# Pacing of the embedding gathers on the GpSimd queue in a raw-Bass recommender kernel

A Trainium2 kernel in raw Bass, reviewed for correctness before it was run.

## The reference

~~~python
import numpy as np
import jax
import jax.numpy as jnp
def _softmax(x, axis=-1):
    return jax.nn.softmax(x, axis=axis)
def _gelu(x):
    return jax.nn.gelu(x, approximate=True)
def _silu(x):
    return jax.nn.silu(x)
def _sigmoid(x):
    return jax.nn.sigmoid(x)
def _layernorm(x, axis=-1, eps=1e-05):
    m = jnp.mean(x, axis=axis, keepdims=True)
    v = jnp.var(x, axis=axis, keepdims=True)
    return (x - m) / jnp.sqrt(v + eps)
def _scatter_add(tgt, idx, src, axis=0):
    return tgt.at[idx].add(src)
def _segment_sum(src, seg, n):
    return jax.ops.segment_sum(src, seg, n)
kernel_name = 'mk_rec_standalone_d1_rec_r8_79e6eb'
def setup_inputs(seed: int=0):
    np.random.seed(seed)
    _w = jnp.asarray
    def _rec_inputs():
        import jax
        import jax.numpy as jnp
        _rk = jax.random.key(seed)
        r_x = jax.random.randint(jax.random.fold_in(_rk, 1), (1024, 32), 0, 1000, jnp.int32)
        return r_x
    r_x = _rec_inputs()
    def _L0_rec_setup():
        import jax, jax.numpy as jnp
        import numpy as np
        F = 32
        V = 1000
        D = 64
        B = 1024
        P = F * (F - 1) // 2
        IN = F * D + P
        H1, H2, OUT = (1024, 512, 1000)
        key = jax.random.key(seed)
        ks = jax.random.split(key, 8)
        x = jax.random.randint(ks[0], (B, F), 0, V)
        emb_tables = jax.random.normal(ks[1], (F, V, D), dtype=jnp.float32) * 0.05
        W1 = jax.random.normal(ks[2], (IN, H1), dtype=jnp.float32) * (1.0 / np.sqrt(IN))
        b1 = jnp.zeros((H1,), dtype=jnp.float32)
        W2 = jax.random.normal(ks[3], (H1, H2), dtype=jnp.float32) * (1.0 / np.sqrt(H1))
        b2 = jnp.zeros((H2,), dtype=jnp.float32)
        W3 = jax.random.normal(ks[4], (H2, OUT), dtype=jnp.float32) * (1.0 / np.sqrt(H2))
        b3 = jnp.zeros((OUT,), dtype=jnp.float32)
        return {'x': x, 'emb_tables': emb_tables, 'W1': W1, 'b1': b1, 'W2': W2, 'b2': b2, 'W3': W3, 'b3': b3}
    _L0_rec_all = _L0_rec_setup()
    _L0_rec_in = {k: v for k, v in _L0_rec_all.items() if k in ('emb_tables', 'W1', 'b1', 'W2', 'b2', 'W3', 'b3')}
    del _L0_rec_all
    return {'r_x': r_x, 'L0_rec_emb_tables': _L0_rec_in['emb_tables'], 'L0_rec_W1': _L0_rec_in['W1'], 'L0_rec_b1': _L0_rec_in['b1'], 'L0_rec_W2': _L0_rec_in['W2'], 'L0_rec_b2': _L0_rec_in['b2'], 'L0_rec_W3': _L0_rec_in['W3'], 'L0_rec_b3': _L0_rec_in['b3']}
def reference(r_x, L0_rec_emb_tables, L0_rec_W1, L0_rec_b1, L0_rec_W2, L0_rec_b2, L0_rec_W3, L0_rec_b3):
    import jax
    import jax.numpy as jnp
    def _L0_rec_ref(x, emb_tables, W1, b1, W2, b2, W3, b3):
        import jax, jax.numpy as jnp
        import numpy as np
        F = 32
        V = 1000
        D = 64
        B = 1024
        P = F * (F - 1) // 2
        IN = F * D + P
        H1, H2, OUT = (1024, 512, 1000)
        e = emb_tables[jnp.arange(F)[None, :], x]
        gram = jnp.einsum('bid,bjd->bij', e, e)
        iu, ju = jnp.triu_indices(F, k=1)
        cross = gram[:, iu, ju]
        h = jnp.concatenate([e.reshape(B, F * D), cross], axis=1)
        h = jax.nn.relu(h @ W1 + b1)
        h = jax.nn.relu(h @ W2 + b2)
        logits = h @ W3 + b3
        return jax.nn.sigmoid(logits)
    y = _L0_rec_ref(r_x, L0_rec_emb_tables, L0_rec_W1, L0_rec_b1, L0_rec_W2, L0_rec_b2, L0_rec_W3, L0_rec_b3)
    return y
_drawn_inputs = setup_inputs
def setup_inputs(seed=0):
    import zlib
    import numpy as np
    out = dict(_drawn_inputs(seed))
    spreads = {'L0_rec_b1': (0.0, 0.384), 'L0_rec_b2': (0.0, 0.312), 'L0_rec_b3': (0.0, 0.1)}
    factors = {'L0_rec_emb_tables': 5.513, 'L0_rec_W1': 5.502}
    for name, (base, spread) in spreads.items():
        noise = np.random.default_rng([zlib.crc32(name.encode()), seed]).standard_normal(out[name].shape)
        drawn = base * np.exp(spread * noise) if base else spread * noise
        out[name] = jnp.asarray(drawn.astype(out[name].dtype))
    for name, factor in factors.items():
        out[name] = (out[name] * factor).astype(out[name].dtype)
    return out
~~~

## The kernel before

This version passed the check below.

~~~python
import concourse.bass as bass
from concourse import mybir
from contextlib import ExitStack
P = 128
B, F, V, D = 1024, 32, 1000, 64
H1, H2, OUT = 1024, 512, 1000
NB = 256
BLOCKS = B // NB
BT = NB // P
KT = F * D // P
KP = KT // 2
QB = NB // 4
GROUPS = QB // 8
CROSS = 4
GROW = F + F // 2
OT = 125
RAWS = 4
RING = 4
XRING = 8
AHEAD = 3
LOADS_AHEAD = 6
def schedule():
    def emb(n, first, last):
        for k in range(first, last):
            if n == 0 and k % 2 == 0 and k // 2 + 1 < KP:
                yield ("tr", n, k // 2 + 1)
            if n > 0 and k % 2 == 1 and (k + 3) // 2 < KP:
                yield ("tr", n, (k + 3) // 2)
            yield ("emb", n, k)
    def l2(n, k):
        yield ("l2", n, k)
        if k % 2 == 1:
            yield ("h2", n, k // 2)
    def l3(n, k):
        yield ("l3", n, k)
        yield ("out", n, k)
    yield ("tr", 0, 0)
    for n in range(BLOCKS):
        if n == 0:
            yield from emb(n, 0, 13)
        else:
            yield from emb(n, 0, 2)
            for k in range(4):
                yield from l2(n - 1, k)
                yield from emb(n, k + 2, k + 3)
            yield from emb(n, 6, 7)
            yield from l3(n - 1, 0)
            yield from emb(n, 7, 9)
            yield from l3(n - 1, 1)
            yield from emb(n, 9, 13)
        yield ("gram", n)
        yield from emb(n, 13, 14)
        yield ("move", n)
        if n > 0:
            yield from l3(n - 1, 2)
        yield from emb(n, 14, 15)
        yield ("pairs", n)
        yield from emb(n, 15, 16)
        yield ("pair", n, 0)
        if n + 1 < BLOCKS:
            yield ("tr", n + 1, 0)
        yield ("pair", n, 1)
        yield ("pair", n, 2)
        if n + 1 < BLOCKS:
            yield ("tr", n + 1, 1)
        yield ("pair", n, 3)
        yield ("h1", n)
        if n > 0:
            yield from l3(n - 1, 3)
    for k in range(4):
        yield from l2(BLOCKS - 1, k)
    for k in range(4):
        yield from l3(BLOCKS - 1, k)
def recsys_kernel(nc, x, tables, w1, b1, w2, b2, w3, b3, ident_in, out):
    fp32, fp32r, i32 = mybir.dt.float32, mybir.dt.float32r, mybir.dt.int32
    ALU = mybir.AluOpType
    ACT = mybir.ActivationFunctionType
    ITEMS = list(schedule())
    STEPS = [item for item in ITEMS if item[0] in ("emb", "pair", "l2", "l3")]
    STEP = {item: u for u, item in enumerate(STEPS)}
    OUTS = [item for item in ITEMS if item[0] == "out"]
    def used_after(*item):
        return STEP[item] + 1
    def outs_before(item):
        return sum(ITEMS.index(o) < ITEMS.index(item) for o in OUTS)
    gd = nc.dram_tensor("gram_scratch", [4 * F, GROW, QB], fp32, kind="Internal").ap()
    ctx = ExitStack()
    with ctx:
        def sb(name, shape, dt):
            return ctx.enter_context(nc.sbuf_tensor(name, shape, dt))
        def pb(name, shape, dt):
            return ctx.enter_context(nc.psum_tensor(name, shape, dt))
        def sem(name):
            return ctx.enter_context(nc.semaphore(name))
        xi = sb("xi", [P, BLOCKS * BT, F], i32)
        offs = sb("offs", [P, BLOCKS * BT, F], i32)
        idx = sb("idx", [P, BLOCKS * BT, F], i32)
        ident = sb("ident", [P, P], fp32)
        b1s = sb("b1s", [P, H1 // P], fp32)
        b2s = sb("b2s", [P, H2 // P], fp32)
        b3s = sb("b3s", [OT, OUT // OT], fp32)
        warm = sb("warm", [OT, 1], fp32)
        emb = sb("emb", [P, 2, KT, BT, 2 * D], fp32)
        xhi = sb("xhi", [P, XRING, NB], fp32r)
        xlo = sb("xlo", [P, XRING, NB], fp32r)
        z = sb("z", [P, P // 4, 4, F], fp32)
        dg = sb("dg", [P, F, QB], fp32)
        gc = sb("gc", [P, 4, CROSS, QB], fp32)
        gchi = sb("gchi", [P, CROSS, NB], fp32r)
        gclo = sb("gclo", [P, CROSS, NB], fp32r)
        h1f = sb("h1f", [P, H1 // P, NB], fp32)
        h1hi = sb("h1hi", [P, H1 // P, NB], fp32r)
        h1lo = sb("h1lo", [P, H1 // P, NB], fp32r)
        h2f = sb("h2f", [P, H2 // P, NB], fp32)
        h2hi = sb("h2hi", [P, H2 // P, NB], fp32r)
        h2lo = sb("h2lo", [P, H2 // P, NB], fp32r)
        res = sb("res", [OT, 2, 2 * NB], fp32)
        wraw = sb("wraw", [P, RAWS, H1], fp32)
        whi = sb("whi", [P, RING, H1], fp32r)
        wlo = sb("wlo", [P, RING, H1], fp32r)
        h1p = pb("h1p", [P, 4, 512], fp32)
        misc = pb("misc", [P, 4, 512], fp32)
        l2p = misc[:, 2:4, :]
        s_const = sem("s_const")
        s_x = sem("s_x")
        s_offs = sem("s_offs")
        s_idx = sem("s_idx")
        s_emb = [[sem(f"s_emb{i}_{m}") for m in range(KP)] for i in range(2)]
        s_raw = [sem(f"s_raw{r}") for r in range(RAWS)]
        s_whi = sem("s_whi")
        s_wlo = sem("s_wlo")
        s_used = sem("s_used")
        s_t = sem("s_t")
        s_xlo = sem("s_xlo")
        s_zeven = sem("s_zeven")
        s_zodd = sem("s_zodd")
        s_gram = sem("s_gram")
        s_dga = sem("s_dga")
        s_dgv = sem("s_dgv")
        s_gdw = sem("s_gdw")
        s_gc = sem("s_gc")
        s_gchi = sem("s_gchi")
        s_gclo = sem("s_gclo")
        s_h1f = sem("s_h1f")
        s_h1hi = sem("s_h1hi")
        s_h1lo = sem("s_h1lo")
        s_h2f = sem("s_h2f")
        s_h2hi = sem("s_h2hi")
        s_h2lo = sem("s_h2lo")
        s_sig = sem("s_sig")
        s_out = [sem(f"s_out{j}") for j in range(2)]
        block = ctx.enter_context(nc.Block())
        def width(kind):
            return OUT if kind == "l3" else H1
        def chunk_in_dram(kind, n, k):
            if kind == "emb":
                return w1[k]
            if kind == "pair":
                return w1[KT + k]
            return w2[k] if kind == "l2" else w3[k]
        def two_tiles(m):
            return slice(2 * m % XRING, 2 * m % XRING + 2)
        def transposed(m):
            return misc[:, m % 2, :].rearrange("p (k b) -> p k b", k=2)
        def by_quad(m, odd, t):
            half = transposed(m)[D * odd:D * (odd + 1), :, P * t:P * (t + 1)]
            return half.rearrange("d k (c q) -> d c q k", c=4)
        def z_of(m, odd, t):
            at = KT * odd + 2 * m
            return z[D * t:D * (t + 1), :, :, at:at + 2].rearrange("d q c k -> d c q k")
        def gram_diagonal(g, c):
            banks = misc[F * c:F * (c + 1), 2 * (g % 2):2 * (g % 2) + 2, :]
            return banks.rearrange("p t (q j) -> p j t q", q=4)[:, F * c:F * (c + 1), :, :]
        def dg_of(g, c):
            return dg[F * c:F * (c + 1), :, :].rearrange("p j (t q) -> p j t q", t=BT)[:, :, :, 4 * g:4 * g + 4]
        @block.sync
        def _(sp):
            def load(u):
                if u >= len(STEPS):
                    return
                kind, n, k = STEPS[u]
                if u >= RAWS:
                    sp.wait_ge(s_wlo, u - RAWS + 1)
                sp.dma_start(wraw[:, u % RAWS, 0:width(kind)],
                             chunk_in_dram(kind, n, k)).then_inc(s_raw[u % RAWS], 16)
            sp.dma_start(xi[:], x).then_inc(s_x, 16)
            load(0)
            sp.dma_start(ident[:], ident_in).then_inc(s_const, 16)
            sp.dma_start(b1s[:], b1).then_inc(s_const, 16)
            sp.dma_start(b2s[:], b2).then_inc(s_const, 16)
            sp.dma_start(b3s[:], b3).then_inc(s_const, 16)
            for u in range(1, LOADS_AHEAD):
                load(u)
            for kind, n, *k in ITEMS:
                if kind in ("emb", "pair", "l2", "l3"):
                    load(STEP[kind, n, k[0]] + LOADS_AHEAD)
                if kind == "gram":
                    if n > 0:
                        sp.wait_ge(s_gc, 64 * n)
                    sp.wait_ge(s_dga, GROUPS // 2 * (n + 1))
                    sp.wait_ge(s_dgv, GROUPS // 2 * (n + 1))
                    sp.dma_start(gd[:, 0:F, :], dg[:]).then_inc(s_gdw, 16)
                    sp.dma_start(gd[:, F:GROW, :], dg[:, 0:F // 2, :]).then_inc(s_gdw, 16)
                if kind == "move":
                    sp.wait_ge(s_gdw, 32 * (n + 1))
                    if n > 0:
                        sp.wait_ge(s_gclo, n)
                    for kk in range(4):
                        src = bass.AP(tensor=gd.tensor, offset=(CROSS * kk + 1) * QB,
                                      ap=[[(GROW + 1) * QB, F], [F * GROW * QB, 4], [1, CROSS * QB]])
                        sp.dma_start(gc[F * kk:F * (kk + 1), :, :, :].rearrange("i c s q -> i c (s q)"),
                                     src).then_inc(s_gc, 16)
                if kind == "out":
                    j = k[0]
                    sp.wait_ge(s_sig, 4 * n + j + 1)
                    sp.dma_start(out.rearrange("(s p) b -> p s b", p=OT)[:, 2 * j:2 * j + 2, n * NB:(n + 1) * NB],
                                 res[:, j % 2, :].rearrange("p (s b) -> p s b", s=2)).then_inc(s_out[j % 2], 16)
            for j in range(2):
                sp.wait_ge(s_out[j], 32 * BLOCKS)
        @block.gpsimd
        def _(pool):
            nc.gpsimd.iota(offs[:], [[0, BLOCKS * BT], [V, F]], base=0, channel_multiplier=0).then_inc(s_offs, 1)
            pool.wait_ge(s_idx, 1)
            for n in range(BLOCKS):
                if n == 1:
                    pool.wait_ge(s_idx, 2)
                for m in range(KP):
                    if n >= 2:
                        pool.wait_ge(s_t, KP * (n - 2) + m + 1)
                    for k in (2 * m, 2 * m + 1):
                        for t in range(BT):
                            for f in range(2):
                                nc.gpsimd.indirect_dma_start(
                                    emb[:, n % 2, k, t, f * D:(f + 1) * D], None, tables,
                                    bass.IndirectOffsetOnAxis(
                                        ap=idx[:, BT * n + t, 2 * k + f:2 * k + f + 1], axis=0),
                                ).then_inc(s_emb[n % 2][m], 16)
        @block.scalar
        def _(act):
            act.wait_ge(s_const, 64)
            nc.scalar.activation(warm[:], b3s[:, 0:1], ACT.Sigmoid)
            def weight_hi(u):
                if u >= len(STEPS):
                    return
                w = width(STEPS[u][0])
                act.wait_ge(s_raw[u % RAWS], 16 * (u // RAWS + 1))
                if u >= RING:
                    act.wait_ge(s_used, u - RING + 1)
                nc.scalar.copy(whi[:, u % RING, 0:w], wraw[:, u % RAWS, 0:w]).then_inc(s_whi, 1)
            def transposed_hi(n, m):
                i = KP * n + m
                act.wait_ge(s_t, i + 1)
                nc.scalar.copy(xhi[:, two_tiles(m), :], transposed(m))
                for t in range(BT):
                    last = nc.scalar.copy(z_of(m, 0, t), by_quad(m, 0, t))
                last.then_inc(s_zeven, 1)
            def gram_copies(n):
                for g in range(0, GROUPS, 2):
                    act.wait_ge(s_gram, GROUPS * n + g + 1)
                    for c in range(4):
                        last = nc.scalar.copy(dg_of(g, c), gram_diagonal(g, c))
                    last.then_inc(s_dga, 1)
            def pairs_hi(n):
                act.wait_ge(s_gc, 64 * (n + 1))
                if n > 0:
                    act.wait_ge(s_used, used_after("pair", n - 1, CROSS - 1))
                nc.scalar.copy(gchi[:].rearrange("p s (t c q) -> p (s t) c q", t=BT, c=4),
                               gc[:].rearrange("p c s (t q) -> p (s t) c q", t=BT)).then_inc(s_gchi, 1)
            def h1_out(n):
                act.wait_ge(s_used, used_after("pair", n, CROSS - 1))
                if n > 0:
                    act.wait_ge(s_h1lo, 4 * n)
                for j in range(H1 // P):
                    nc.scalar.activation(h1f[:, j, :], h1p[:, j // 2, NB * (j % 2):NB * (j % 2 + 1)], ACT.Relu,
                                         bias=b1s[:, j:j + 1]).then_inc(s_h1f, 1)
            def h2_out(n, bank):
                act.wait_ge(s_used, used_after("l2", n, 2 * bank + 1))
                if n > 0:
                    act.wait_ge(s_h2lo, 2 * n)
                for i in range(2):
                    j = 2 * bank + i
                    nc.scalar.activation(h2f[:, j, :], l2p[:, bank, NB * i:NB * (i + 1)], ACT.Relu,
                                         bias=b2s[:, j:j + 1]).then_inc(s_h2f, 1)
            def outputs(n, j):
                act.wait_ge(s_used, used_after("l3", n, j))
                if 2 * n + j // 2 > 0:
                    act.wait_ge(s_out[j % 2], 16 * (2 * n + j // 2))
                for i in range(2):
                    last = nc.scalar.activation(res[:, j % 2, NB * i:NB * (i + 1)],
                                                l2p[0:OT, j % 2, NB * i:NB * (i + 1)], ACT.Sigmoid,
                                                bias=b3s[:, 2 * j + i:2 * j + i + 1])
                last.then_inc(s_sig, 1)
            for u in range(AHEAD):
                weight_hi(u)
            for kind, n, *k in ITEMS:
                if kind in ("emb", "pair", "l2", "l3"):
                    weight_hi(STEP[kind, n, k[0]] + AHEAD)
                if kind == "tr":
                    transposed_hi(n, k[0])
                if kind == "gram":
                    if n > 0:
                        act.wait_ge(s_gdw, 32 * n)
                    gram_copies(n)
                if kind == "pairs":
                    pairs_hi(n)
                if kind == "h1":
                    h1_out(n)
                if kind == "h2":
                    h2_out(n, k[0])
                if kind == "out":
                    outputs(n, k[0])
        @block.vector
        def _(dve):
            dve.wait_ge(s_x, 16)
            dve.wait_ge(s_offs, 1)
            nc.vector.tensor_tensor(idx[:, 0:BT, :], xi[:, 0:BT, :], offs[:, 0:BT, :], ALU.add).then_inc(s_idx, 1)
            nc.vector.tensor_tensor(idx[:, BT:, :], xi[:, BT:, :], offs[:, BT:, :], ALU.add).then_inc(s_idx, 1)
            def weight_lo(u):
                if u >= len(STEPS):
                    return
                w = width(STEPS[u][0])
                dve.wait_ge(s_whi, u + 1)
                nc.vector.tensor_tensor(wlo[:, u % RING, 0:w], wraw[:, u % RAWS, 0:w],
                                        whi[:, u % RING, 0:w].bitcast(fp32), ALU.subtract).then_inc(s_wlo, 1)
            def transposed_lo(n, m):
                i = KP * n + m
                dve.wait_ge(s_zeven, i + 1)
                nc.vector.tensor_tensor(xlo[:, two_tiles(m), :], transposed(m),
                                        xhi[:, two_tiles(m), :].bitcast(fp32), ALU.subtract).then_inc(s_xlo, 1)
                for t in range(BT):
                    last = nc.vector.tensor_copy(z_of(m, 1, t), by_quad(m, 1, t))
                last.then_inc(s_zodd, 1)
            def gram_copies(n):
                for g in range(1, GROUPS, 2):
                    dve.wait_ge(s_gram, GROUPS * n + g + 1)
                    for c in range(4):
                        last = nc.vector.tensor_copy(dg_of(g, c), gram_diagonal(g, c))
                    last.then_inc(s_dgv, 1)
            def pairs_lo(n):
                dve.wait_ge(s_gchi, n + 1)
                nc.vector.tensor_tensor(gclo[:].rearrange("p s (t c q) -> p (s t) c q", t=BT, c=4),
                                        gc[:].rearrange("p c s (t q) -> p (s t) c q", t=BT),
                                        gchi[:].bitcast(fp32).rearrange("p s (t c q) -> p (s t) c q", t=BT, c=4),
                                        ALU.subtract).then_inc(s_gclo, 1)
            def split(full, hi, lo, j, full_at, hi_sem, hi_at, lo_sem):
                two = slice(2 * j, 2 * j + 2)
                dve.wait_ge(*full_at)
                nc.vector.tensor_copy(hi[:, two, :], full[:, two, :]).then_inc(hi_sem, 1)
                dve.wait_ge(hi_sem, hi_at)
                nc.vector.tensor_tensor(lo[:, two, :], full[:, two, :], hi[:, two, :].bitcast(fp32),
                                        ALU.subtract).then_inc(lo_sem, 1)
            def h1_split(n):
                if n > 0:
                    dve.wait_ge(s_used, used_after("l2", n - 1, 3))
                for j in range(4):
                    split(h1f, h1hi, h1lo, j, (s_h1f, 8 * n + 2 * j + 2), s_h1hi, 4 * n + j + 1, s_h1lo)
            def h2_split(n, j):
                if n > 0:
                    dve.wait_ge(s_used, used_after("l3", n - 1, 3))
                split(h2f, h2hi, h2lo, j, (s_h2f, 4 * n + 2 * j + 2), s_h2hi, 2 * n + j + 1, s_h2lo)
            for u in range(AHEAD):
                weight_lo(u)
            for kind, n, *k in ITEMS:
                if kind in ("emb", "pair", "l2", "l3"):
                    weight_lo(STEP[kind, n, k[0]] + AHEAD)
                if kind == "tr":
                    transposed_lo(n, k[0])
                if kind == "gram":
                    if n > 0:
                        dve.wait_ge(s_gdw, 32 * n)
                    gram_copies(n)
                if kind == "pairs":
                    pairs_lo(n)
                if kind == "h1":
                    h1_split(n)
                if kind == "h2":
                    h2_split(n, k[0])
        @block.tensor
        def _(pe):
            pe.wait_ge(s_const, 64)
            def three(dst, slot, cols, hi, lo, start, stop):
                nc.tensor.matmul(dst, whi[:, slot, cols], hi, start=start, stop=False, skip_group_check=True)
                nc.tensor.matmul(dst, whi[:, slot, cols], lo, start=False, stop=False, skip_group_check=True)
                return nc.tensor.matmul(dst, wlo[:, slot, cols], hi, start=False, stop=stop,
                                        skip_group_check=True)
            def transposes(n, m):
                i = KP * n + m
                pe.wait_ge(s_emb[n % 2][m], 128 * (n // 2 + 1))
                if i >= 2:
                    pe.wait_ge(s_zodd, i - 1)
                if n > 0 and m < 2:
                    pe.wait_ge(s_dga, GROUPS // 2 * n)
                    pe.wait_ge(s_dgv, GROUPS // 2 * n)
                for k in range(2):
                    for t in range(BT):
                        last = nc.tensor.transpose(misc[:, m % 2, NB * k + P * t:NB * k + P * (t + 1)],
                                                   emb[:, n % 2, 2 * m + k, t, :], ident[:])
                last.then_inc(s_t, 1)
            def gram(n):
                pe.wait_ge(s_zeven, KP * (n + 1))
                pe.wait_ge(s_zodd, KP * (n + 1))
                if n > 0:
                    pe.wait_ge(s_sig, outs_before(("gram", n)))
                for g in range(GROUPS):
                    if g >= 2:
                        pe.wait_ge(s_dgv if g % 2 else s_dga, GROUPS // 2 * n + g // 2)
                    for q in range(4):
                        for t in range(BT):
                            zq = z[D * t:D * (t + 1), 4 * g + q, :, :].rearrange("d c f -> d (c f)")
                            last = nc.tensor.matmul(misc[:, 2 * (g % 2) + t, P * q:P * (q + 1)], zq, zq,
                                                    start=True, stop=True)
                    last.then_inc(s_gram, 1)
            def layer1(kind, n, k, slot):
                if kind == "emb":
                    pe.wait_ge(s_xlo, KP * n + k // 2 + 1)
                    hi, lo = xhi[:, k % XRING, :], xlo[:, k % XRING, :]
                else:
                    pe.wait_ge(s_gclo, n + 1)
                    hi, lo = gchi[:, k, :], gclo[:, k, :]
                first, final = (kind, k) == ("emb", 0), (kind, k) == ("pair", CROSS - 1)
                for j in range(H1 // P):
                    if first and n > 0 and j % 2 == 0:
                        pe.wait_ge(s_h1f, 8 * (n - 1) + j + 2)
                    last = three(h1p[:, j // 2, NB * (j % 2):NB * (j % 2 + 1)], slot,
                                 slice(P * j, P * (j + 1)), hi, lo, first and j % 2 == 0, final)
                return last
            def layer2(n, k, slot):
                bank, half = k // 2, k % 2
                if k == 0:
                    if n > 0:
                        pe.wait_ge(s_sig, 4 * n)
                    grams = GROUPS // 2 * (min(n + 1, BLOCKS - 1) if n + 1 < BLOCKS else BLOCKS)
                    pe.wait_ge(s_dga, grams)
                    pe.wait_ge(s_dgv, grams)
                for c in range(4):
                    if bank == 0 and c % 2 == 0:
                        pe.wait_ge(s_h1lo, 4 * n + 2 * half + c // 2 + 1)
                    for i in range(2):
                        last = three(l2p[:, bank, NB * i:NB * (i + 1)], slot,
                                     slice(2 * P * c + P * i, 2 * P * c + P * (i + 1)),
                                     h1hi[:, 4 * half + c, :], h1lo[:, 4 * half + c, :],
                                     (half, c, i) == (0, 0, 0), (half, c) == (1, 3))
                return last
            def layer3(n, k, slot):
                if k == 0:
                    pe.wait_ge(s_h2lo, 2 * n + 1)
                if k >= 2:
                    pe.wait_ge(s_sig, 4 * n + k - 1)
                    if n + 1 < BLOCKS:
                        pe.wait_ge(s_dga, GROUPS // 2 * (n + 2))
                        pe.wait_ge(s_dgv, GROUPS // 2 * (n + 2))
                for c in range(H2 // P):
                    if (k, c) == (0, 2):
                        pe.wait_ge(s_h2lo, 2 * n + 2)
                    for i in range(2):
                        last = three(l2p[0:OT, k % 2, NB * i:NB * (i + 1)], slot,
                                     slice(2 * OT * c + OT * i, 2 * OT * c + OT * (i + 1)),
                                     h2hi[:, c, :], h2lo[:, c, :], (c, i) == (0, 0), c == 3)
                return last
            for kind, n, *k in ITEMS:
                if kind == "tr":
                    transposes(n, k[0])
                if kind == "gram":
                    gram(n)
                if kind in ("emb", "pair", "l2", "l3"):
                    u = STEP[kind, n, k[0]]
                    pe.wait_ge(s_wlo, u + 1)
                    if kind in ("emb", "pair"):
                        last = layer1(kind, n, k[0], u % RING)
                    elif kind == "l2":
                        last = layer2(n, k[0], u % RING)
                    else:
                        last = layer3(n, k[0], u % RING)
                    last.then_inc(s_used, 1)
def pair_rows():
    import numpy as np
    rows = np.full((CROSS, P), -1)
    for t in range(CROSS):
        for kk in range(4):
            shift = CROSS * kk + t + 1
            for i in range(F if shift < F // 2 else F // 2):
                a, b = sorted(2 * (j % KT) + j // KT for j in (i, (i + shift) % F))
                rows[t, F * kk + i] = F * D + a * F - a * (a + 1) // 2 + b - a - 1
    return rows
def kernel(r_x, L0_rec_emb_tables, L0_rec_W1, L0_rec_b1, L0_rec_W2, L0_rec_b2, L0_rec_W3, L0_rec_b3):
    import numpy as np
    import concourse.bacc as bacc
    from concourse import mybir as mb
    from concourse.bass_utils import run_bass_kernel_spmd
    w1_in = np.asarray(L0_rec_W1)
    rows = pair_rows()
    w_pair = np.zeros((CROSS * P, H1), w1_in.dtype)
    w_pair[rows.ravel() >= 0] = w1_in[rows[rows >= 0]]
    w1 = np.concatenate([w1_in[:F * D], w_pair]).reshape(KT + CROSS, P, H1)
    w2 = np.asarray(L0_rec_W2).reshape(2, 4, P, 2, 2 * P).transpose(3, 0, 2, 1, 4).reshape(4, P, 8 * P)
    w3 = np.asarray(L0_rec_W3).reshape(4, P, 4, 2 * OT).transpose(2, 1, 0, 3).reshape(4, P, 8 * OT)
    arrays = {
        "x": np.asarray(r_x).reshape(BLOCKS * BT, P, F).transpose(1, 0, 2),
        "tables": np.asarray(L0_rec_emb_tables).reshape(F * V, D),
        "w1": w1,
        "b1": np.asarray(L0_rec_b1).reshape(H1 // P, P).T,
        "w2": w2,
        "b2": np.asarray(L0_rec_b2).reshape(H2 // P, P).T,
        "w3": w3,
        "b3": np.asarray(L0_rec_b3).reshape(OUT // OT, OT).T,
        "ident": np.eye(P, dtype=np.float32),
    }
    nc = bacc.Bacc("TRN2", target_bir_lowering=False, num_devices=1)
    args = [nc.dram_tensor(k + "_dram", v.shape, mb.dt.from_np(v.dtype), kind="ExternalInput").ap()
            for k, v in arrays.items()]
    out = nc.dram_tensor("out_dram", (OUT, B), mb.dt.float32, kind="ExternalOutput").ap()
    recsys_kernel(nc, *args, out)
    r = run_bass_kernel_spmd(nc, [{k + "_dram": np.ascontiguousarray(v) for k, v in arrays.items()}], core_ids=[0])
    return np.ascontiguousarray(np.asarray(r.results[0]["out_dram"]).T)
~~~

## The change

The kernel gathers embedding rows with 256 indirect DMAs issued from GpSimd, while weight loads and Gram scratch traffic are issued from the Sync queue. The change places a short GpSimd `iota` into a scratch tile `gap` after each gather. The gathers then go out at a steadier pace and leave room on the shared DMA engines for the weight stream. The arithmetic, buffers and semaphore protocol stay as they were.

~~~diff
--- before.py
+++ after.py
@@ -99,8 +99,9 @@
         b1s = sb("b1s", [P, H1 // P], fp32)
         b2s = sb("b2s", [P, H2 // P], fp32)
         b3s = sb("b3s", [OT, OUT // OT], fp32)
         warm = sb("warm", [OT, 1], fp32)
+        gap = sb("gap", [P, 96], i32)
         emb = sb("emb", [P, 2, KT, BT, 2 * D], fp32)
         xhi = sb("xhi", [P, XRING, NB], fp32r)
         xlo = sb("xlo", [P, XRING, NB], fp32r)
         z = sb("z", [P, P // 4, 4, F], fp32)
@@ -234,8 +235,9 @@
                                     emb[:, n % 2, k, t, f * D:(f + 1) * D], None, tables,
                                     bass.IndirectOffsetOnAxis(
                                         ap=idx[:, BT * n + t, 2 * k + f:2 * k + f + 1], axis=0),
                                 ).then_inc(s_emb[n % 2][m], 16)
+                                nc.gpsimd.iota(gap[:], [[1, 96]], base=0, channel_multiplier=0)
         @block.scalar
         def _(act):
             act.wait_ge(s_const, 64)
             nc.scalar.activation(warm[:], b3s[:, 0:1], ACT.Sigmoid)
~~~

## The check

The check is the build for the chip, then a run in the instruction-level simulator with its race detector on. The run must end, and the outputs must be finite and agree with the reference within bounds. The ways it can end:

A. it passes
B. a data race: two accesses to the same memory (SBUF, PSUM or DRAM) that nothing orders, a PSUM bank conflict among them
C. a semaphore race: a wait that different increments can meet, or an increment or clear that is not ordered with a wait and can change what the wait sees
D. deadlock or hang: instructions wait on each other for ever, whether the build finds the cycle, the simulator stops, or the run times out
E. NaN or inf turns up in an output or on the way
F. wrong values: finite, but they differ from the reference by more than the check allows
G. a read of memory that was never written or still holds another tile's data, or an access out of bounds
H. the build refuses the kernel: no space, an operand or instruction that the hardware rules do not allow, or a check of the builder such as low-precision accumulation
I. the chip stops the program with an error

## The review, before the run

The diff adds one SBUF tensor and one GpSimd instruction inside the innermost gather loop. Everything else is the version that passed, so the review covers what those two lines can disturb.

**Writers and readers of `gap`.** The only writer is `nc.gpsimd.iota(gap[:], [[1, 96]], ...)`. No instruction reads the tile and no DMA touches it. It runs 4 blocks × 8 pairs × 2 × 2 × 2 = 256 times over the same 384 bytes per partition, with no semaphore. No read-after-write or write-after-read pair can exist. The one open hazard is write-after-write between successive iotas on one engine.

**That write-after-write pair.** This place deserves the least trust. The GPSIMD page of the Trainium skill says consecutive Pool instructions do not synchronise the eight cores with each other. The danger it describes is a read of partitions that a different core wrote. Here each core writes only its own 16 partitions in every iota, so a core's writes follow its own program order. Every iota also writes the same values.

The remaining question is whether the detector demands a semaphore for same-engine rewrites. The older code shows it accepting in-order completion on one engine. ScalarE's `xhi` copy carries no increment, and VectorE relies on the later `last.then_inc(s_zeven, 1)` to cover it. On TensorE, the three matmuls of `three` rewrite one PSUM region with no wait between them. Against that, `split` waits on its own engine with `dve.wait_ge(hi_sem, hi_at)`, but that guards a read-after-write. No earlier Pool rewrite exists as a precedent, so a race report stays possible.

**Semaphore counts.** `.then_inc(s_emb[n % 2][m], 16)` is still attached to the DMA, and the iota increments nothing. Each `(n, m)` issues 2 × 2 × 2 = 8 gathers, which is 128. This matches `pe.wait_ge(s_emb[n % 2][m], 128 * (n // 2 + 1))`. The two uses of a semaphore are separated by `pool.wait_ge(s_t, KP * (n - 2) + m + 1)`. No new wait can meet the wrong increment.

**Deadlock.** The iota waits on nothing and holds nothing another engine needs. Pool still passes its `s_idx` and `s_t` waits in the same order. Later gathers only delay `transposes`, whose wait is a count. The extra work is 256 iotas of 96 elements, too little to matter for run time.

**Order assumptions that timing could expose.** The protocol around `emb`, `z`, `misc` and the weight ring uses explicit waits. Slower gathers move events but remove no ordering edge. Reuse of the `emb` half still needs `s_t`. `idx` and `offs` are untouched by the new instruction.

**Space.** Per partition the large tensors are:
- `emb` 32 KiB
- `xhi` and `xlo` 16 KiB
- `z` 16 KiB
- `dg` 8 KiB
- `gc`, `gchi` and `gclo` 12 KiB
- the h1 set 24 KiB and the h2 set 12 KiB
- `res` 4 KiB
- the weight rings 48 KiB
- `xi`, `offs` and `idx` 3 KiB

With the small tensors this is about 176 KiB. Adding 384 bytes stays well below the roughly 208 KiB usable that the SBUF page of the Trainium skill gives. As 384 is a multiple of 128, later tensors keep their alignment.

**Operand rules.** The output is int32 in SBUF, shape `[128, 96]`, and the pattern `[[1, 96]]` covers exactly 96 elements. The existing `offs` iota uses the same call form with two pattern entries for a 3-D tensor. GpSimd does not touch PSUM here.

**Numerics and uninitialised reads.** No value that reaches the output depends on `gap`. The hi/lo splits, Gram path and biases are unchanged. `gap` is written before anything could read it, and nothing does. `warm` is already an on-chip result that nobody reads, and it passed.

**Engine contention.** A write-only GpSimd instruction can wait for the port pair shared with VectorE. That costs time and does not affect the result.

Chances: A 0.66, B 0.27, C 0.01, D 0.01, E 0.005, F 0.01, G 0.005, H 0.025, I 0.005.

Forecast: A

## The result

The version failed with a data race.

~~~text
RaceCondition: Single-core race (core 0)
WRITE(gap) without proper synchronization with prior op WRITE(gap) which is Pool instruction #8, but this WRITE is only synchronized with Pool instructions through #6.
Prior Instruction I-360 :  PL Iota out=[dt.int32@gap_set:[[96, 128], [1, 96]]] pattern=[[1, 96]] base=0 channel_multiplier=0 
Current Instruction I-364 :  PL Iota out=[dt.int32@gap_set:[[96, 128], [1, 96]]] pattern=[[1, 96]] base=0 channel_multiplier=0 
~~~

## The repair

A later version passed the same check. Against the failing version:

~~~diff
--- before.py
+++ after.py
@@ -126,6 +126,7 @@
         s_x = sem("s_x")
         s_offs = sem("s_offs")
         s_idx = sem("s_idx")
+        s_gap = sem("s_gap")
         s_emb = [[sem(f"s_emb{i}_{m}") for m in range(KP)] for i in range(2)]
         s_raw = [sem(f"s_raw{r}") for r in range(RAWS)]
         s_whi = sem("s_whi")
@@ -222,6 +223,7 @@
         def _(pool):
             nc.gpsimd.iota(offs[:], [[0, BLOCKS * BT], [V, F]], base=0, channel_multiplier=0).then_inc(s_offs, 1)
             pool.wait_ge(s_idx, 1)
+            gaps = 0
             for n in range(BLOCKS):
                 if n == 1:
                     pool.wait_ge(s_idx, 2)
@@ -236,7 +238,10 @@
                                     bass.IndirectOffsetOnAxis(
                                         ap=idx[:, BT * n + t, 2 * k + f:2 * k + f + 1], axis=0),
                                 ).then_inc(s_emb[n % 2][m], 16)
-                                nc.gpsimd.iota(gap[:], [[1, 96]], base=0, channel_multiplier=0)
+                                gaps += 1
+                                nc.gpsimd.iota(gap[:], [[1, 96]], base=0,
+                                               channel_multiplier=0).then_inc(s_gap, 1)
+                                pool.wait_ge(s_gap, gaps)
         @block.scalar
         def _(act):
             act.wait_ge(s_const, 64)
~~~

## Which parts matter

Each of these was run through the same check:

- only the part of the repair at lines 129 to 129 (from `s_emb = [[sem(f"s_emb{i}_{m}") for m in range(KP)] for i in range(2)]`) of the failing version: failed with a data race, as before
- only the part of the repair at lines 225 to 225 (from `for n in range(BLOCKS):`) of the failing version: failed with a data race, as before
- the repair without its part at lines 239 to 239 (from `nc.gpsimd.iota(gap[:], [[1, 96]], base=0, channel_multiplier=0)`) of the failing version: failed with a data race, as before

## Why

The fault is the added line `nc.gpsimd.iota(gap[:], [[1, 96]], base=0, channel_multiplier=0)`. It sits in the innermost gather loop, writes the same tile on every trip, carries no `.then_inc`, and has no wait behind it. The loop runs 4 × 8 × 2 × 2 × 2 = 256 times, so there are 255 successive pairs of writes to the same bytes. None has a semaphore edge made from the earlier iota's completion.

The other waits on the Pool queue do not supply that edge:

- `pool.wait_ge(s_idx, 1)` stands before the loop. VectorE's add behind it waited on `s_offs`, which the `offs` iota raises. The chain therefore vouches for the `offs` iota and for nothing after it.
- `pool.wait_ge(s_idx, 2)` at `n == 1` is met by VectorE's second add, which also depends only on `s_x` and `s_offs`.
- `pool.wait_ge(s_t, ...)` starts only at `n >= 2`. Blocks 0 and 1 together issue 2 × 64 = 128 iotas before it.
- `s_emb` is raised by the gathers, not by the iotas, and Pool never waits on it.

The message states this directly. The earlier write to `gap` is Pool instruction #8, and the later write is "only synchronized with Pool instructions through #6". Both printed instructions are the same iota on the same `gap_set` pattern. That #6 is the `offs` iota, covered through `s_offs` and `s_idx`, fits the code. The numbering is not explained in the output, so this stays an inference, as does the exact trip of the two iotas.

Program order on Pool does not stand in for the edge. The check wants a wait or an explicit drain between two Pool instructions that write the same SBUF bytes, even when both come from one queue.

The repair attaches `.then_inc(s_gap, 1)` to the iota and follows it with `pool.wait_ge(s_gap, gaps)`, where `gaps` has just been raised by one. After trip g the semaphore can reach g only when iota g has completed. Pool does not go on to the next gather or iota before that. Every write-after-write pair is then ordered, up to a count of 256. This is real ordering, not a way to hide the pair from the detector. What it orders, though, is a set of identical writes that nobody reads.

The runs of parts agree. The `s_gap` declaration alone fails as before, and so does `gaps = 0` alone. The repair without its part at line 239 fails as before too, so that part is needed. The other two parts only supply the semaphore and the counter that it uses. Within the line 239 part, the increment and the wait were not tried separately; by the code an increment nobody waits on orders nothing (not run). Removing the iota and `gap` gives back the version that passed.

The wait comes directly after the iota, so it also holds back the next gather. Placing it just before the next iota should be enough for the race (not run). The output does not show whether either version paces the gathers in a useful way.

The gathers, `s_emb` counts, `idx`, `emb` and all other engines have no part in the fault.

## On a chip

Probably no harm: with `base=0` and `channel_multiplier=0` every iota writes the same values into `gap`, and no instruction or DMA reads the tile, so any order of the writes leaves the outputs alone. This rests on the code; the GPSIMD page of the Trainium skill adds that each core serves its own 16 partitions of every instruction, and that the danger lies in reading what a different core wrote. No run on a chip is shown.

## The review in hindsight

The review named the cause. It said of the iota's write-after-write "This place deserves the least trust", gave B 0.27, and then chose A.

The step that went wrong is to settle the question of same-engine rewrites with "The older code shows it accepting in-order completion on one engine." Neither precedent fits. ScalarE's `xhi` copy is covered for another engine's reader by a later increment on the same queue. That is not one engine writing the same bytes twice with no wait. The three matmuls of `three` are TensorE accumulations into PSUM, and what the check allows there was carried over to Pool unchecked.

The code held no such precedent in SBUF. Where ScalarE and VectorE rewrite SBUF, a semaphore chain stands in between: `whi` waits on `s_used`, `dg` on `s_gdw`, `h1f` on `s_h1lo`, `res` on `s_out`. A check that ordered same-engine rewrites by queue position would not need these for the rewrite itself, though they also guard readers. So the passing version held no unsynchronised SBUF rewrite on those buffers, and `gap` was the first.

The argument that each core writes the same values in its own order bears on the chip. It does not bear on whether the race detector sees an edge. The counts, space and deadlock sections were sound.

## What to carry to other kernels

When a change adds an instruction to a loop in raw Bass, check its output tile for write-after-write against its own previous trip, even if the tile is scratch that nobody reads. On the Pool queue the race detector did not take program order as ordering; the passing form was an increment on the instruction and a wait for the running count. Before citing a precedent that same-engine rewrites are accepted, find one on the same engine, in the same memory, with no semaphore chain through another engine.
